# Rescheduling of the per-tile side work (query projection, output projection, image-prompt softmax) across the five head-group steps of the attention loop, on the scalar, vector and tensor engines

A Trainium2 kernel in raw Bass, reviewed for correctness before it was run.

## The reference

~~~python
import numpy as np
import jax
import jax.numpy as jnp
def _softmax(x, axis=-1):
    return jax.nn.softmax(x, axis=axis)
def _gelu(x):
    return jax.nn.gelu(x, approximate=True)
def _silu(x):
    return jax.nn.silu(x)
def _sigmoid(x):
    return jax.nn.sigmoid(x)
def _layernorm(x, axis=-1, eps=1e-05):
    m = jnp.mean(x, axis=axis, keepdims=True)
    v = jnp.var(x, axis=axis, keepdims=True)
    return (x - m) / jnp.sqrt(v + eps)
def _scatter_add(tgt, idx, src, axis=0):
    return tgt.at[idx].add(src)
def _segment_sum(src, seg, n):
    return jax.ops.segment_sum(src, seg, n)
kernel_name = 'mk_xattn_seq_d1_seqx_r2_40f633'
def setup_inputs(seed: int=0):
    np.random.seed(seed)
    _w = jnp.asarray
    def _rec_inputs():
        import jax
        import jax.numpy as jnp
        _rk = jax.random.key(seed)
        x = -0.000719 + 1.001 * jax.random.normal(jax.random.fold_in(_rk, 1), (2, 2048, 640), jnp.float32)
        _lenS = 2048 - jax.random.randint(jax.random.fold_in(_rk, 7), (2,), 0, max(1, 2048 // 4) + 1, jnp.int32)
        _lenS2 = 154 - jax.random.randint(jax.random.fold_in(_rk, 8), (2,), 0, max(1, 154 // 4) + 1, jnp.int32)
        _ctx_2048P = jax.random.normal(jax.random.fold_in(_rk, 11), (2, 16, 1024), jnp.float32)
        _ctx_2048c = jax.random.dirichlet(jax.random.fold_in(_rk, 511), 0.3 * jnp.ones((16,), jnp.float32), (2, 154))
        _ctx_2048t = jnp.einsum('bsk,bkd->bsd', _ctx_2048c, _ctx_2048P)
        _ctx_2048t = _ctx_2048t * jax.lax.rsqrt(jnp.mean(jnp.square(_ctx_2048t)) + 1e-12) * 0.953939
        ctx_2048 = 0.00257118 + 0.99863 * (_ctx_2048t + 0.3 * jax.random.normal(jax.random.fold_in(_rk, 611), (2, 154, 1024), jnp.float32))
        fside_S_0 = jax.random.uniform(jax.random.fold_in(_rk, 12), (2048,), jnp.float32, 0.0, 0.999706)
        return (x, ctx_2048, fside_S_0)
    x, ctx_2048, fside_S_0 = _rec_inputs()
    def _L0_xattn_setup():
        import jax, jax.numpy as jnp
        import numpy as np
        HEADS = 20
        NUM_TOKENS = 4
        IP_SCALE = 1.0
        SEM_SCALE = 0.5
        RESCALE = 1.0
        EPS = 1e-12
        def _l2norm(x, axis=-1):
            n = jnp.sqrt(jnp.sum(x * x, axis=axis, keepdims=True))
            return x / jnp.maximum(n, EPS)
        key = jax.random.key(seed)
        ks = jax.random.split(key, 10)
        B, S, C = (2, 512, 640)
        T, E = (81, 1024)
        inp = {'hidden_states': jax.random.normal(ks[0], (B, S, C), jnp.float32), 'encoder_hidden_states': jax.random.normal(ks[1], (B, T, E), jnp.float32), 'spatial_mask': jax.random.uniform(ks[2], (S,), jnp.float32), 'W_q': jax.random.normal(ks[3], (C, C), jnp.float32) * C ** (-0.5), 'W_k': jax.random.normal(ks[4], (E, C), jnp.float32) * E ** (-0.5), 'W_v': jax.random.normal(ks[5], (E, C), jnp.float32) * E ** (-0.5), 'W_k_ip': jax.random.normal(ks[6], (E, C), jnp.float32) * E ** (-0.5), 'W_v_ip': jax.random.normal(ks[7], (E, C), jnp.float32) * E ** (-0.5), 'W_out': jax.random.normal(ks[8], (C, C), jnp.float32) * C ** (-0.5), 'b_out': jnp.zeros((C,), jnp.float32)}
        return inp
    _L0_xattn_all = _L0_xattn_setup()
    _L0_xattn_in = {k: v for k, v in _L0_xattn_all.items() if k in ('W_q', 'W_k', 'W_v', 'W_k_ip', 'W_v_ip', 'W_out', 'b_out')}
    del _L0_xattn_all
    return {'x': x, 'ctx_2048': ctx_2048, 'fside_S_0': fside_S_0, 'L0_xattn_W_q': _L0_xattn_in['W_q'], 'L0_xattn_W_k': _L0_xattn_in['W_k'], 'L0_xattn_W_v': _L0_xattn_in['W_v'], 'L0_xattn_W_k_ip': _L0_xattn_in['W_k_ip'], 'L0_xattn_W_v_ip': _L0_xattn_in['W_v_ip'], 'L0_xattn_W_out': _L0_xattn_in['W_out'], 'L0_xattn_b_out': _L0_xattn_in['b_out']}
def reference(x, ctx_2048, fside_S_0, L0_xattn_W_q, L0_xattn_W_k, L0_xattn_W_v, L0_xattn_W_k_ip, L0_xattn_W_v_ip, L0_xattn_W_out, L0_xattn_b_out):
    import jax
    import jax.numpy as jnp
    def _L0_xattn_ref(hidden_states, encoder_hidden_states, spatial_mask, W_q, W_k, W_v, W_k_ip, W_v_ip, W_out, b_out):
        import jax, jax.numpy as jnp
        import numpy as np
        HEADS = 20
        NUM_TOKENS = 4
        IP_SCALE = 1.0
        SEM_SCALE = 0.5
        RESCALE = 1.0
        EPS = 1e-12
        def _l2norm(x, axis=-1):
            n = jnp.sqrt(jnp.sum(x * x, axis=axis, keepdims=True))
            return x / jnp.maximum(n, EPS)
        B, S, C = hidden_states.shape
        H = HEADS
        Dh = C // H
        attn_scale = Dh ** (-0.5)
        residual = hidden_states
        text_ehs = encoder_hidden_states[:, :-NUM_TOKENS]
        ip_ehs = encoder_hidden_states[:, -NUM_TOKENS:]
        def heads(x):
            return x.reshape(B, -1, H, Dh).transpose(0, 2, 1, 3)
        q = heads(hidden_states @ W_q)
        k_t = heads(text_ehs @ W_k)
        v_t = heads(text_ehs @ W_v)
        scores_t = jnp.einsum('bhsd,bhtd->bhst', q, k_t) * attn_scale
        probs_t = jax.nn.softmax(scores_t, axis=-1)
        text_out = jnp.einsum('bhst,bhtd->bhsd', probs_t, v_t)
        text_out = text_out.transpose(0, 2, 1, 3).reshape(B, S, C)
        k_ip = heads(ip_ehs @ W_k_ip)
        v_ip = heads(ip_ehs @ W_v_ip)
        attn_scores = jnp.einsum('bhsd,bhnd->bhsn', q, k_ip) * attn_scale
        qsem = jnp.einsum('bhst,bte->bhse', probs_t, text_ehs)
        qsem = _l2norm(qsem)
        ip_n = _l2norm(ip_ehs)
        sem = jnp.einsum('bhse,bne->bhsn', qsem, ip_n)
        sem = jax.lax.stop_gradient(sem)
        fused = attn_scores + SEM_SCALE * sem
        probs_ip = jax.nn.softmax(fused, axis=-1)
        probs_ip = probs_ip * spatial_mask[None, None, :, None]
        ip_out = jnp.einsum('bhsn,bhnd->bhsd', probs_ip, v_ip)
        ip_out = ip_out.transpose(0, 2, 1, 3).reshape(B, S, C)
        out = text_out + IP_SCALE * ip_out
        out = out @ W_out + b_out
        out = out + residual
        return out / RESCALE
    x = _L0_xattn_ref(x, ctx_2048, fside_S_0, L0_xattn_W_q, L0_xattn_W_k, L0_xattn_W_v, L0_xattn_W_k_ip, L0_xattn_W_v_ip, L0_xattn_W_out, L0_xattn_b_out)
    return x
_drawn_inputs = setup_inputs
def setup_inputs(seed=0):
    import zlib
    import numpy as np
    out = dict(_drawn_inputs(seed))
    spreads = {'L0_xattn_b_out': (0.0, 0.1)}
    factors = {}
    for name, (base, spread) in spreads.items():
        noise = np.random.default_rng([zlib.crc32(name.encode()), seed]).standard_normal(out[name].shape)
        drawn = base * np.exp(spread * noise) if base else spread * noise
        out[name] = jnp.asarray(drawn.astype(out[name].dtype))
    for name, factor in factors.items():
        out[name] = (out[name] * factor).astype(out[name].dtype)
    return out
~~~

## The kernel before

This version passed the check below.

Parts that the change does not touch are left out, as marked.

~~~python
from contextlib import ExitStack
import concourse.bass as bass
from concourse import mybir
F32 = mybir.dt.float32
F16 = mybir.dt.float16
ACT = mybir.ActivationFunctionType
ALU = mybir.AluOpType
AX_X = mybir.AxisListType.X
P = 128
HEADS = 20
NIP = 4
EPS = 1e-12
SEM_SCALE = 0.5
BANK_B, BANK_T, BANK_N, BANK_M = 0, 2, 4, 6
def repeated(ap, axis, n):
    shape = list(ap.shape)
    shape[axis] = n
    return ap.broadcast_to(shape)
def xattn_program(nc, x, ctx, mask, w_q, w_k, w_v, w_k_ip, w_v_ip, w_out, b_out, out):
    B, S, C = x.shape
    TA, E = ctx.shape[1:]
    T = TA - NIP
    TR = T - P
    D = C // HEADS
    SCALE = float(D) ** -0.5
    CC = C // P
    EC = E // P
    HG = P // D
    NG = HEADS // HG
    NPR = HEADS // 2
    TPB = S // P
    NT = B * TPB
    HALF = C // 2
    NHN = HEADS * NIP
    W = D + NIP + 1 + T
    W_A, W_Z, W_G = D, D + NIP, D + NIP + 1
    WR = W_G + TR
    HI, LO = 0, 1
    assert D == 32 and NG == CC == 5 and 0 < TR <= D and TA * 2 <= 512 and W * 2 <= 512
    C_REST = B * P
    C_IP = C_REST + B * 32
    C_IPN = C_IP + B * NIP
    C_ALL = C_IPN + B * NIP
    x_t = x.rearrange("b (t p) c -> (b t) p c", p=P)
    out_t = out.rearrange("b (t p) c -> (b t) p c", p=P)
    with ExitStack() as stack:
        def sb(name, shape, dt=F32):
            return stack.enter_context(nc.sbuf_tensor(name, shape, dt))
        def sem(name):
            return stack.enter_context(nc.semaphore(name))
        ps = stack.enter_context(nc.psum_tensor("ps", [P, 8, 512], F32))
# ... lines 52 to 56 left out
        p_up = sb("p_up", [P, 1])
        wq_hl = sb("wq_hl", [P, 2, CC, C], F16)
        wo_hl = sb("wo_hl", [P, 2, CC, C], F16)
        wv_hl = sb("wv_hl", [P, 2, B, C], F16)
        mask_sb = sb("mask_sb", [P, TPB])
        bias_sb = sb("bias_sb", [P, C])
        k_tab = sb("k_tab", [P, B, HG, NG, TA], F16)
        t_main = sb("t_main", [P, 2, B, HEADS, W], F16)
        t_rest = sb("t_rest", [P, 2, B, NPR, 2, WR], F16)
        x_in = sb("x_in", [P, 2, C])
        fac = sb("fac", [P, 32])
        mx = sb("mx", [P, 16])
        AREA = 29200
        area = sb("area", [P, AREA])
        cut = [0]
        def part(rows, *dims, dt=F32):
            n = 1
            for d in dims:
                n *= d
            words = n if dt == F32 else (n + 1) // 2
            view = area[0:rows, cut[0]:cut[0] + words]
            cut[0] += words
# ... lines 79 to 94 left out
        mask_rows = part(TPB, P)
        vip_blk = part(P, B, CC * (NHN // CC + NHN))
        w_stage = part(P, 2, EC, C)
        wq_sb = part(P, CC, C)
        wo_sb = part(P, CC, C)
        k_nat = part(P, 2, B, NG, TA, dt=F16)
        g_nat = part(P, 2, B, W - D + 1, dt=F16)
# ... lines 102 to 108 left out
        rT = part(P, 2, 2, P, dt=F16)
        stats = part(P, 2, HEADS, W_G)
        text = part(P, HEADS, D)
        oT = part(P, 2, CC + 1, P, dt=F16)
        x_res = part(P, 2, C)
        y = part(P, 2, C)
        x_hat = part(P, C)
        x_junk = part(P, C)
        xT = part(P, 2, CC, P, dt=F16)
        q_hl = part(P, 2, CC * P, dt=F16)
        q_stack = part(P, 2, HG, NG * P, dt=F16)
        x_sq = part(P, 2)
        x_sqg = part(P, 2)
        x_rn = part(P, 2)
        row_n = part(P, 2)
        row_c = part(P, 2)
        s_max = part(P, 2, HG)
        s_bias = part(P, 2, HG)
        ege = part(P, 2, HEADS)
        ip_score = part(P, 2, HEADS, NIP)
        z_inv = part(P, HEADS)
        z_rho = part(P, HEADS)
        z_sq = part(P, HEADS)
        n_sq = part(P, HEADS)
        n_inv = part(P, HEADS)
        sem_raw = part(P, HEADS, NIP)
        fused = part(P, HEADS, NIP)
        f_max = part(P, HEADS)
        f_diff = part(P, HEADS, NIP)
        e_ip = part(P, HEADS, NIP)
        ip_sum = part(P, HEADS)
        ip_inv = part(P, HEADS)
        ip_w = part(P, HEADS)
        p_ip = part(P, P)
        (R_CTX, R_WK, R_WKI, R_WV, R_WVI, R_WQ, R_WO, KF, KIF, VF, AF, GF, G2F, WQF, WOF, C1, C2,
         RHO, WVF, YM, GSC, R_WVJ, SCR0, SCR1, SCR2, N_WVJ) = range(26)
        (N_CTX, N_WK, N_WKI, N_WV, N_WVI, N_WQ, N_WO, M0) = range(8)
        def F(k):
            return fac[:, k:k + 1]
        def N(k):
            return mx[:, k:k + 1]
        ld_ctx, ld_ip, ld_k, ld_v, ld_kip, ld_vip, ld_q, ld_out, ld_small = (
            sem(f"ld_{n}") for n in ("ctx", "ip", "k", "v", "kip", "vip", "q", "out", "small"))
        ident_ready, zeroed, half_ready, ident_zero, ip_sq_ready, ip_guard, ip_rn_ready, ip_nrm_ready = (
            sem(n) for n in ("ident_ready", "zeroed", "half_ready", "ident_zero", "ip_sq_ready",
                             "ip_guard", "ip_rn_ready", "ip_nrm_ready"))
        part_max, all_max, fac_link, fac_ready = (
            sem(n) for n in ("part_max", "all_max", "fac_link", "fac_ready"))
        job_done, job_act, job_dve = sem("job_done"), sem("job_act"), sem("job_dve")
        wsplit_hi, wsplit_lo, k_stacked, tables_ready = (
            sem(n) for n in ("wsplit_hi", "wsplit_lo", "k_stacked", "tables_ready"))
        ld_x = [sem("ld_x0"), sem("ld_x1")]
        ld_qs = [sem("ld_qs0"), sem("ld_qs1")]
        ld_res = [sem("ld_res0"), sem("ld_res1")]
        st_y = [sem("st_y0"), sem("st_y1")]
        xsq_ready, xsq_guard, xrn_ready, xhat_ready, rown_ready, rowc_ready = (
            sem(n) for n in ("xsq_ready", "xsq_guard", "xrn_ready", "xhat_ready", "rown_ready", "rowc_ready"))
        xT_psum, xT_hi, xT_lo, q_psum, q_hi, q_lo = (
            sem(n) for n in ("xT_psum", "xT_hi", "xT_lo", "q_psum", "q_hi", "q_lo"))
        scores, max_ready, bias_ready, e_ready, rest_scaled, rest_hi, rest_lo = (
            sem(n) for n in ("scores", "max_ready", "bias_ready", "e_ready", "rest_scaled", "rest_hi",
                             "rest_lo"))
        eT_psum, rT_psum, eT_hi, eT_lo, rT_ready, prod, stats_ready, dots = (
            sem(n) for n in ("eT_psum", "rT_psum", "eT_hi", "eT_lo", "rT_ready", "prod", "stats_ready", "dots"))
        z_link, z_ready, text_ready, nsq_ready, ninv_ready, chain = (
            sem(n) for n in ("z_link", "z_ready", "text_ready", "nsq_ready", "ninv_ready", "chain"))
        diff_ready, eip_ready, ipw_ready, pip_ready, pip_zero = (
            sem(n) for n in ("diff_ready", "eip_ready", "ipw_ready", "pip_ready", "pip_zero"))
        oT_psum, oT_hi, oT_lo, y_psum, y_ready, res_ready = (
            sem(n) for n in ("oT_psum", "oT_hi", "oT_lo", "y_psum", "y_ready", "res_ready"))
        block = stack.enter_context(nc.Block())
        jobs = [("ctxT", c, 0, "act" if c % 2 else "dve") for c in range(EC)]
        jobs += [("kT", g, 0, "both") for g in range(NG)]
        jobs += [("v", b, h, "both") for b in range(B) for h in range(2)]
        jobs += [("v_rest", h, 0, "both") for h in range(2)]
        jobs += [("kip", 0, 0, "both")]
        jobs += [("g", b, 0, "both") for b in range(B)] + [("g_rest", 0, 0, "both")]
        jobs += [("mask", 0, 0, "act"), ("vip", 0, 0, "act")]
        jobs += [("wv", b, h, "both") for b in range(B) for h in range(2)]
        def job_at(kind):
            return [k for k, j in enumerate(jobs) if j[0] == kind]
        def by_act(k):
            return sum(j[3] in ("act", "both") for j in jobs[:k + 1])
        def by_dve(k):
            return sum(j[3] in ("dve", "both") for j in jobs[:k + 1])
        def emptied(eng, k):
            if jobs[k][3] == "act":
                eng.wait_ge(job_act, by_act(k))
            else:
                eng.wait_ge(job_dve, by_dve(k))
        def prepared(eng):
# ... lines 200 to 205 left out
        NP, PPB = NT // 2, TPB // 2
        SEGMENTS = []
# ... lines 208 to 210 left out
        def tiles(eng):
            for lo, hi, b in SEGMENTS:
                if hi - lo == 1:
                    for u in range(2):
                        yield lo * 2 + u, u, b, lo == b * PPB
                else:
                    with eng.Fori(lo, hi) as pair:
                        for u in range(2):
                            yield pair * 2 + u, u, b, False
        def known(n):
            return isinstance(n, int)
        def before(n, k):
            return known(n) and n < k
        def loads_ahead(n):
            return not known(n) or n + 2 < NT
        @block.sync
        def _(sp):
# ... lines 228 to 267 left out
            for n, u, _b, _f in tiles(sp):
# ... lines 269 to 277 left out
                if not before(n, 2):
                    sp.wait_ge(y_ready, n - 1)
                    sp.dma_start(out_t[n - 2], y[:, u, :]).then_inc(st_y[u], 16)
            sp.wait_ge(y_ready, NT - 2)
            sp.dma_start(x_res[:, 1, :], x_t[NT - 1]).then_inc(ld_res[1], 16)
            for n in (NT - 2, NT - 1):
                sp.wait_ge(y_ready, n + 1)
                sp.dma_start(out_t[n], y[:, n % 2, :]).then_inc(st_y[n % 2], 16)
            for k in range(2):
                sp.wait_ge(st_y[k], 16 * NT // 2)
        @block.gpsimd
        def _(pool):
# ... lines 290 to 350 left out
            def split_rest(i, g):
# ... lines 352 to 355 left out
                if not (known(i) and i < 1):
                    pool.wait_ge(rT_psum, i)
                nc.gpsimd.tensor_tensor(rest_up, src, up, ALU.mult).then_inc(rest_scaled, 1)
                nc.gpsimd.tensor_tensor(e_rest[:, :, HI], src, up, ALU.mult).then_inc(rest_hi, 1)
                pool.wait_ge(rest_scaled, i + 1)
                pool.wait_ge(rest_hi, i + 1)
# ... lines 362 to 432 left out
        FACTORS = {"kT": 1, "v": 2, "v_rest": 2, "kip": 5, "g": 1, "g_rest": 1, "wv": 6}
        X_UP, Q_DOWN, P_UP = 2.0 ** 10, 2.0 ** -8, 2.0 ** 14
        @block.scalar
        def _(act):
# ... lines 437 to 456 left out
            def row_squares(n, u):
                act.wait_ge(ld_x[u], (n - u + 2) * 8)
                if not before(n, 1):
                    act.wait_ge(xsq_guard, n)
                nc.scalar.activation(x_junk, x_in[:, u, :], ACT.Square, accum_out=x_sq[:, u:u + 1]
                                     ).then_inc(xsq_ready, 1)
            def x_high(n):
                act.wait_ge(xT_psum, n + 1)
                if not before(n, 1):
                    act.wait_ge(q_psum, n)
                copy(xT[:, HI], ps_m[:, 0:C].rearrange("p (c s) -> p c s", c=CC), X_UP
                     ).then_inc(xT_hi, 1)
            def q_high(n, u):
                act.wait_ge(q_psum, n + 1)
                if not before(n, 1):
                    act.wait_ge(ld_qs[1 - u], (n + u) * 128)
                copy(q_hl[:, HI, :], ps_m[:, 0:C], Q_DOWN).then_inc(q_hi, 1)
            def e_high(i, par):
                act.wait_ge(eT_psum, i + 1)
                if not (known(i) and i < 2):
                    act.wait_ge(prod, i - 1)
                copy(eT[:, par, HI, :], ps[:, BANK_T, :], P_UP).then_inc(eT_hi, 1)
            def copy_rest(i, par):
                act.wait_ge(rT_psum, i + 1)
                copy(rT[:, par].rearrange("p a s -> p (a s)"),
                     ps[:, BANK_T + 1, 0:P].bitcast(F16)).then_inc(rT_ready, 1)
            def copy_stats(i, g, u):
# ... lines 484 to 486 left out
                copy(dst, src[:, :, :, 0:W_G]).then_inc(stats_ready, 1)
            def exps(i, par, g, u):
                act.wait_ge(bias_ready, i + 1)
                if not (known(i) and i < NG):
                    act.wait_ge(dots, i - NG + 1)
                for j in range(HG):
                    src = ps[:, BANK_B + j // 2, (j % 2) * TA:(j % 2) * TA + T]
                    last = nc.scalar.activation(e[:, g, j, :], src, ACT.Exp, bias=s_bias[:, par, j:j + 1],
                                                scale=row_c[:, u:u + 1])
                last.then_inc(e_ready, 1)
            def exp_ip(n):
                act.wait_ge(diff_ready, n + 1)
                nc.scalar.activation(e_ip, f_diff, ACT.Exp).then_inc(eip_ready, 1)
            def out_high(n):
                act.wait_ge(oT_psum, n + 1)
                if not before(n, 1):
                    act.wait_ge(y_psum, 2 * n)
                copy(oT[:, HI], ps_m[:, 0:C + P].rearrange("p (c s) -> p c s", c=CC + 1)
                     ).then_inc(oT_hi, 1)
            for n in range(2):
                row_squares(n, n)
            for n in range(2):
                x_high(n)
                q_high(n, n)
            exps(0, 0, 0, 0)
            for n, u, _b, _f in tiles(act):
                for g in range(NG):
                    i = n * NG + g
                    par = (u * NG + g) % 2
                    if g == 4 and not before(n, 1):
                        exp_ip(n - 1)
                    e_high(i, par)
                    if g == 0 and not before(n, 2):
                        out_high(n - 2)
                    if not (known(i) and i == NT * NG - 1):
                        exps(i + 1, 1 - par, (g + 1) % NG, u if g < NG - 1 else 1 - u)
                    if g == 4 and loads_ahead(n):
                        q_high(n + 2, u)
                    copy_rest(i, par)
                    if g == 2 and loads_ahead(n):
                        x_high(n + 2)
                    if not (known(i) and i < 1):
                        copy_stats(i - 1, (g - 1) % NG, u if g >= 1 else 1 - u)
                    if g == 0 and loads_ahead(n):
                        row_squares(n + 2, u)
            copy_stats(NT * NG - 1, NG - 1, 1)
            out_high(NT - 2)
            exp_ip(NT - 1)
            out_high(NT - 1)
        @block.vector
        def _(dve):
            def ts(o, i, s1, s2=None, op0=ALU.mult, op1=None):
                if s2 is None:
                    return nc.vector.tensor_scalar(o, i, s1, None, op0)
                return nc.vector.tensor_scalar(o, i, s1, s2, op0, op1 or ALU.mult)
            def low_part(o, i, f, high):
                return nc.vector.scalar_tensor_tensor(out=o, in0=i, scalar=f, in1=high, op0=ALU.mult,
                                                      op1=ALU.subtract)
            links = [0]
            def link(ins):
                links[0] += 1
                ins.then_inc(fac_link, 1)
                dve.wait_ge(fac_link, links[0])
            def largest(dst, src):
                return nc.vector.tensor_reduce(dst, src, axis=AX_X, op=ALU.max, apply_absolute_value=True)
            def magnitude(m, k, src, r):
                if src is not None:
# ... lines 554 to 556 left out
                link(ts(N(m), N(m), 1e-15, op0=ALU.max))
                link(nc.vector.reciprocal(F(r), N(m)))
            dve.wait_ge(ld_ip, 16 * B)
            nc.vector.tensor_tensor_reduce(out=ip_nrm, in0=ip_raw, in1=ip_raw, scale=1.0,
                                           scalar=0.0, op0=ALU.mult, op1=ALU.add,
                                           accum_out=ip_sq).then_inc(ip_sq_ready, 1)
            dve.wait_ge(ip_sq_ready, 1)
            ts(ip_sqg, ip_sq, EPS * EPS, op0=ALU.max).then_inc(ip_guard, 1)
            link(nc.vector.memset(fac[:, SCR0:SCR2 + 1], 0.0))
            dve.wait_ge(ld_ctx, 32 * B)
            link(largest(fac[0:P, SCR0:SCR0 + 1], ctx_main.rearrange("p a n -> p (a n)")))
# ... lines 568 to 622 left out
            for k in range(len(jobs)):
# ... lines 624 to 626 left out
                if kind == "mask":
                    dve.wait_ge(job_dve, by_dve(k))
                    dve.wait_ge(zeroed, 6)
                    for hl in range(2):
                        for b in range(B):
                            src = g_nat[:, hl, b:b + 1, 0:W - D]
                            nc.vector.tensor_copy(t_main[:, hl, b, :, D:W], repeated(src, 1, HEADS))
                            for q in range(4):
                                rows, r = slice(32 * q, 32 * q + TR), slice(32 * b, 32 * b + TR)
                                vr = v_rest[r, hl, :].rearrange("p (n h d) -> p n h d", h=2, d=D)
                                nc.vector.tensor_copy(t_rest[rows, hl, b, :, q % 2, 0:D], vr[:, :, q % 2, :])
                                last = nc.vector.tensor_copy(
                                    t_rest[rows, hl, b, :, q % 2, D:WR],
                                    repeated(g_rest[r, hl:hl + 1, 0:WR - D], 1, NPR))
# ... lines 641 to 644 left out
                if who == "both":
                    dve.wait_ge(job_act, by_act(k))
                    dve.wait_ge(fac_ready, FACTORS[kind])
                empty(k, None, low_part, nc.vector.tensor_copy
                      ).then_inc(job_dve, 1)
            prepared(dve)
            def row_factors(n, u):
                dve.wait_ge(xrn_ready, n + 1)
                if not before(n, 2):
                    dve.wait_ge(e_ready, (n - 1) * NG)
                nc.vector.reciprocal(row_n[:, u:u + 1], x_rn[:, u:u + 1]).then_inc(rown_ready, 1)
                dve.wait_ge(rown_ready, n + 1)
                ts(row_c[:, u:u + 1], row_n[:, u:u + 1], F(C1)).then_inc(rowc_ready, 1)
            def x_low(n):
                dve.wait_ge(xT_hi, n + 1)
                low_part(xT[:, LO], ps_m[:, 0:C].rearrange("p (c s) -> p c s", c=CC), X_UP, xT[:, HI]
                         ).then_inc(xT_lo, 1)
            def q_low(n):
                dve.wait_ge(q_hi, n + 1)
                low_part(q_hl[:, LO, :], ps_m[:, 0:C], Q_DOWN, q_hl[:, HI, :]).then_inc(q_lo, 1)
            def maxima(i, par, g, u):
                dve.wait_ge(scores, i + 1)
                src = ps[:, BANK_B:BANK_B + 2, 0:2 * TA].rearrange("p b (h t) -> p b h t", h=2)
                nc.vector.tensor_reduce(s_max[:, par, :].rearrange("p (b h) -> p b h", b=2),
                                        src[:, :, :, 0:T], axis=AX_X, op=ALU.max).then_inc(max_ready, 1)
                ts(ip_score[:, u, g * HG:(g + 1) * HG, :].rearrange("p (b h) n -> p b h n", b=2),
                   src[:, :, :, T:TA], row_n[:, u:u + 1], F(C2))
                dve.wait_ge(max_ready, i + 1)
                ts(s_bias[:, par, :], s_max[:, par, :], row_c[:, u:u + 1], -1.0).then_inc(bias_ready, 1)
            def e_low(i, par):
                dve.wait_ge(eT_hi, i + 1)
                low_part(eT[:, par, LO, :], ps[:, BANK_T, :], P_UP, eT[:, par, HI, :]).then_inc(eT_lo, 1)
            def group_dots(i, g, u):
                dve.wait_ge(prod, i + 1)
                for j in range(HG):
                    lo = (j % 2) * W + W_G
                    last = nc.vector.tensor_tensor_reduce(
                        out=e[:, g, j, :], in0=ps[:, BANK_N + j // 2, lo:lo + T], in1=e[:, g, j, :],
                        scale=1.0, scalar=0.0, op0=ALU.mult, op1=ALU.add,
                        accum_out=ege[:, u, g * HG + j:g * HG + j + 1])
                last.then_inc(dots, 1)
            CH = 6
            def tail_a(n, u):
                z = stats[:, u, :, W_Z]
                dve.wait_ge(stats_ready, (n + 1) * NG)
                if not before(n, 1):
                    dve.wait_ge(text_ready, n)
                nc.vector.tensor_tensor(z_sq, z, z, ALU.mult).then_inc(chain, 1)
                nc.vector.reciprocal(z_inv, z).then_inc(z_link, 1)
                dve.wait_ge(chain, n * CH + 1)
                dve.wait_ge(dots, (n + 1) * NG)
                nc.vector.scalar_tensor_tensor(out=n_sq, in0=z_sq, scalar=F(GSC), in1=ege[:, u, :],
                                               op0=ALU.mult, op1=ALU.max).then_inc(nsq_ready, 1)
                dve.wait_ge(z_link, n + 1)
                ts(z_rho, z_inv, F(RHO)).then_inc(z_ready, 1)
            def tail_b(n, u):
                dve.wait_ge(ninv_ready, n + 1)
                nc.vector.tensor_tensor(sem_raw, stats[:, u, :, W_A:W_Z],
                                        repeated(n_inv.rearrange("p (h a) -> p h a", a=1), 2, NIP), ALU.mult
                                        ).then_inc(chain, 1)
                dve.wait_ge(chain, n * CH + 2)
                nc.vector.scalar_tensor_tensor(out=fused, in0=sem_raw, scalar=SEM_SCALE * 2.0 ** -14,
                                               in1=ip_score[:, u], op0=ALU.mult, op1=ALU.add
                                               ).then_inc(chain, 1)
                dve.wait_ge(chain, n * CH + 3)
                nc.vector.tensor_reduce(f_max, fused, axis=AX_X, op=ALU.max).then_inc(chain, 1)
                dve.wait_ge(chain, n * CH + 4)
                nc.vector.tensor_tensor(f_diff, fused, repeated(f_max.rearrange("p (h a) -> p h a", a=1), 2, NIP),
                                        ALU.subtract).then_inc(diff_ready, 1)
            def tail_c(n, col):
                dve.wait_ge(eip_ready, n + 1)
                nc.vector.reduce_sum(ip_sum, e_ip, AX_X).then_inc(chain, 1)
                dve.wait_ge(chain, n * CH + 5)
                nc.vector.reciprocal(ip_inv, ip_sum).then_inc(chain, 1)
                dve.wait_ge(chain, n * CH + 6)
                ts(ip_w, ip_inv, mask_sb[:, col], P_UP).then_inc(ipw_ready, 1)
                dve.wait_ge(ipw_ready, n + 1)
                if not before(n, 1):
                    dve.wait_ge(oT_psum, n)
                nc.vector.tensor_tensor(
                    p_ip[:, 0:NHN].rearrange("p (h n) -> p h n", n=NIP), e_ip,
                    repeated(ip_w.rearrange("p (h a) -> p h a", a=1), 2, NIP), ALU.mult
                ).then_inc(pip_ready, 1)
            def out_low(n):
                dve.wait_ge(oT_hi, n + 1)
                nc.vector.tensor_tensor(oT[:, LO], ps_m[:, 0:C + P].rearrange("p (c s) -> p c s", c=CC + 1),
                                        oT[:, HI], ALU.subtract).then_inc(oT_lo, 1)
            def add_residual(n, u):
                dve.wait_ge(y_psum, 2 * (n + 1))
                dve.wait_ge(res_ready, n + 1)
                if not before(n, 2):
                    dve.wait_ge(st_y[u], (n - u) * 8)
                nc.vector.scalar_tensor_tensor(
                    out=y[:, u, :].rearrange("p (b n) -> p b n", b=2), in0=ps[:, BANK_M:BANK_M + 2, 0:HALF],
                    scalar=F(YM), in1=x_res[:, u, :].rearrange("p (b n) -> p b n", b=2),
                    op0=ALU.mult, op1=ALU.add).then_inc(y_ready, 1)
            dve.wait_ge(pip_zero, 1)
            for n in range(2):
                row_factors(n, n)
            for n in range(2):
                x_low(n)
                q_low(n)
            dve.wait_ge(rowc_ready, 2)
            maxima(0, 0, 0, 0)
            for n, u, b, _f in tiles(dve):
                for g in range(NG):
                    i = n * NG + g
                    par = (u * NG + g) % 2
                    if not (known(i) and i == NT * NG - 1):
                        if g == NG - 1:
                            dve.wait_ge(rowc_ready, n + 2)
                        maxima(i + 1, 1 - par, (g + 1) % NG, u if g < NG - 1 else 1 - u)
                    if g == 2 and not before(n, 2):
                        add_residual(n - 2, u)
                    if g == 3 and loads_ahead(n):
                        x_low(n + 2)
                    e_low(i, par)
                    if g == 0 and not before(n, 2):
                        out_low(n - 2)
                    if g == 4 and loads_ahead(n):
                        row_factors(n + 2, u)
                        q_low(n + 2)
                    if not (known(i) and i < 1):
                        group_dots(i - 1, (g - 1) % NG, u if g >= 1 else 1 - u)
                    if g == 1 and not before(n, 1):
                        tail_a(n - 1, 1 - u)
                    if g == 3 and not before(n, 1):
                        tail_b(n - 1, 1 - u)
                    if g == 4 and not before(n, 1):
                        within = (n - 1) % TPB if known(n) else n - 1 - b * TPB
                        tail_c(n - 1, bass.ds(within, 1))
            n = NT - 1
            group_dots(NT * NG - 1, NG - 1, 1)
            out_low(n - 1)
            add_residual(n - 1, 0)
            tail_a(n, 1)
            tail_b(n, 1)
            tail_c(n, bass.ds(TPB - 1, 1))
            out_low(n)
            add_residual(n, 1)
        PASSES = ((HI, HI), (HI, LO), (LO, HI))
        @block.tensor
        def _(pe):
            pe.wait_ge(ident_ready, 2)
            pe.wait_ge(ld_ctx, 32 * B)
            def run_job(k):
                kind, a, h, _ = jobs[k]
                bank = ps[:, k % 4, :]
                if k >= 4:
                    emptied(pe, k - 4)
# ... lines 795 to 807 left out
                if kind == "wv":
                    pe.wait_ge(ld_out, 16)
                    emptied(pe, job_at("vip")[0])
                    for c in range(CC):
                        last = nc.tensor.matmul(bank[:, 0:HALF], vip_blk[:, a, c * NHN:c * NHN + P],
                                                wo_sb[:, c, h * HALF:(h + 1) * HALF],
                                                start=(c == 0), stop=(c == CC - 1))
                    return last
                if k == job_at("kT")[0]:
# ... lines 817 to 821 left out
                if kind in ("kip", "vip"):
                    slot = 0 if kind == "kip" else 1
                    for g in range(CC):
                        for c in range(EC):
                            last = nc.tensor.matmul(
# ... lines 827 to 830 left out
                for c in range(EC):
# ... lines 832 to 842 left out
                    elif kind == "v":
                        last = nc.tensor.matmul(bank[:, 0:HALF], ctxT[:, c, a * P:(a + 1) * P],
                                                w_stage[:, 1, c, h * HALF:(h + 1) * HALF],
                                                start=first, stop=stop)
                    else:
                        last = nc.tensor.matmul(bank[0:B * 32, 0:HALF], ctxT[:, c, C_REST:C_IP],
                                                w_stage[:, 1, c, a * HALF:(a + 1) * HALF],
                                                start=first, stop=stop)
                return last
            def transpose_x(n):
# ... lines 853 to 855 left out
                last.then_inc(xT_psum, 1)
            def queries(n, chunks):
                if 0 in chunks:
                    pe.wait_ge(xT_lo, n + 1)
# ... lines 860 to 876 left out
            def transpose_out(n):
# ... lines 878 to 881 left out
                nc.tensor.transpose(ps_m[:, C:C + P], p_ip, ident[:]).then_inc(oT_psum, 1)
            def output_product(n, h, b):
                cols = slice(h * HALF, (h + 1) * HALF)
                dst = ps[:, BANK_M + h, 0:HALF]
                for o_part, w_part in PASSES:
                    if h == 0 and (o_part, w_part) == PASSES[0]:
                        pe.wait_ge(oT_lo, n + 1)
                    for c in range(CC):
                        nc.tensor.matmul(dst, oT[:, o_part, c, :], wo_hl[:, w_part, c, cols],
                                         start=((o_part, w_part) == PASSES[0] and c == 0), stop=False)
                    last = nc.tensor.matmul(dst, oT[:, o_part, CC, :], wv_hl[:, w_part, b, cols],
                                            start=False, stop=((o_part, w_part) == PASSES[-1]))
                last.then_inc(y_psum, 1)
            def main_product(i, par, g, b):
                pe.wait_ge(eT_hi, i + 1)
                pe.wait_ge(rT_ready, i + 1)
                if not (known(i) and i < 1):
                    pe.wait_ge(stats_ready, i)
                for pr in range(2):
                    for e_part, t_part in PASSES:
                        if pr == 0 and e_part == LO:
                            pe.wait_ge(eT_lo, i + 1)
                        for hh in range(2):
                            j = 2 * pr + hh
                            nc.tensor.matmul(ps[:, BANK_N + pr, hh * W:(hh + 1) * W],
                                             eT[:, par, e_part, j * P:(j + 1) * P],
                                             t_main[:, t_part, b, g * HG + j, :],
                                             start=(hh == 0 and (e_part, t_part) == PASSES[0]), stop=False,
                                             skip_group_check=True)
                    dst = ps[:, BANK_N + pr, 0:2 * W].rearrange("p (h w) -> p h w", h=2)[:, :, 0:WR]
                    for t_part in range(2):
                        last = nc.tensor.matmul(dst, rT[:, par, pr, :], t_rest[:, t_part, b, 2 * g + pr],
                                                start=False, stop=(t_part == 1), skip_group_check=True)
                last.then_inc(prod, 1)
            def transpose_main(i, g):
                if not (known(i) and i < 1):
                    pe.wait_ge(eT_lo, i)
                for j in range(HG):
# ... lines 920 to 931 left out
            for n in range(2):
                if n:
                    pe.wait_ge(q_lo, n)
                transpose_x(n)
                queries(n, range(CC))
            pe.wait_ge(ld_qs[0], 256)
            pe.wait_ge(q_lo, 2)
            group_scores(0, 0, 0, 0)
            for n, u, b, first_pair in tiles(pe):
                for g in range(NG):
                    i = n * NG + g
                    par = (u * NG + g) % 2
                    pe.wait_ge(e_ready, i + 1)
                    if not (known(i) and i == NT * NG - 1):
                        nb = b
                        if g == NG - 1:
                            pe.wait_ge(ld_qs[1 - u], (n + u + 2) * 128)
                            if known(n):
                                nb = (n + 1) // TPB
                        group_scores(i + 1, (g + 1) % NG, u if g < NG - 1 else 1 - u, nb)
                    transpose_main(i, g)
                    if g == 0 and not before(n, 2):
                        if known(n) and n + 1 >= NT:
                            pe.wait_ge(y_ready, n - 2)
                        else:
                            pe.wait_ge(q_lo, n + 2)
                        transpose_out(n - 2)
                    if g == 4 and loads_ahead(n):
                        queries(n + 2, (3, 4))
                    if not (known(i) and i < 1):
                        pb = b - 1 if first_pair and b and u == 0 and g == 0 else b
                        main_product(i - 1, 1 - par, (g - 1) % NG, pb)
                    transpose_rest(i)
                    if g < 2 and not before(n, 2):
                        pb = b - 1 if first_pair and b else b
                        output_product(n - 2, g, pb)
                    if g == 2 and loads_ahead(n):
                        if not before(n, 2):
                            pe.wait_ge(y_ready, n - 1)
                        elif n == 1:
                            pe.wait_ge(q_lo, 3)
                        transpose_x(n + 2)
                    if g == 3 and loads_ahead(n):
                        queries(n + 2, (0, 1, 2))
            main_product(NT * NG - 1, 1, NG - 1, B - 1)
            for n in (NT - 2, NT - 1):
                pe.wait_ge(y_ready, n)
                transpose_out(n)
                output_product(n, 0, B - 1)
                output_product(n, 1, B - 1)
_INS = ["x", "ctx_2048", "fside_S_0", "L0_xattn_W_q", "L0_xattn_W_k", "L0_xattn_W_v",
        "L0_xattn_W_k_ip", "L0_xattn_W_v_ip", "L0_xattn_W_out", "L0_xattn_b_out"]
def kernel(**inputs):
    import numpy as np
    import concourse.bacc as bacc
    from concourse.bass_utils import run_bass_kernel_spmd
    nc = bacc.Bacc("TRN2", target_bir_lowering=False, num_devices=1)
    arrays, args = {}, []
    for name in _INS:
        a = np.ascontiguousarray(inputs[name])
        arrays[f"in_{name}"] = a
        args.append(nc.dram_tensor(f"in_{name}", a.shape, mybir.dt.from_np(a.dtype),
                                   kind="ExternalInput").ap())
    shape = tuple(inputs["x"].shape)
    out = nc.dram_tensor("out", shape, F32, kind="ExternalOutput").ap()
# ... lines 997 to 1000 left out
~~~

## The change

The side jobs of each tile move so that the main product and the rest transposes run first in every group step. The query evacuation moves to the start of the next tile, the output transposes to the end of step 0, and the output product to steps 1 and 2. The x transpose and the query projection follow in steps 3 and 4. The image-prompt softmax now runs after the next tile's scores begin, so the scores of the finished tile are first copied into a new buffer `ip_kept`, guarded by its own semaphore.

~~~diff
--- before.py
+++ after.py
@@ -125,8 +125,9 @@
         s_max = part(P, 2, HG)
         s_bias = part(P, 2, HG)
         ege = part(P, 2, HEADS)
         ip_score = part(P, 2, HEADS, NIP)
+        ip_kept = part(P, HEADS, NIP)
         z_inv = part(P, HEADS)
         z_rho = part(P, HEADS)
         z_sq = part(P, HEADS)
         n_sq = part(P, HEADS)
@@ -171,8 +172,9 @@
         eT_psum, rT_psum, eT_hi, eT_lo, rT_ready, prod, stats_ready, dots = (
             sem(n) for n in ("eT_psum", "rT_psum", "eT_hi", "eT_lo", "rT_ready", "prod", "stats_ready", "dots"))
         z_link, z_ready, text_ready, nsq_ready, ninv_ready, chain = (
             sem(n) for n in ("z_link", "z_ready", "text_ready", "nsq_ready", "ninv_ready", "chain"))
+        ip_kept_ready = sem("ip_kept_ready")
         diff_ready, eip_ready, ipw_ready, pip_ready, pip_zero = (
             sem(n) for n in ("diff_ready", "eip_ready", "ipw_ready", "pip_ready", "pip_zero"))
         oT_psum, oT_hi, oT_lo, y_psum, y_ready, res_ready = (
             sem(n) for n in ("oT_psum", "oT_hi", "oT_lo", "y_psum", "y_ready", "res_ready"))
@@ -512,24 +514,24 @@
             for n, u, _b, _f in tiles(act):
                 for g in range(NG):
                     i = n * NG + g
                     par = (u * NG + g) % 2
-                    if g == 4 and not before(n, 1):
-                        exp_ip(n - 1)
+                    if g == 0 and not before(n, 1) and not (known(n) and n + 1 >= NT):
+                        q_high(n + 1, 1 - u)
+                    if g == 1 and not before(n, 2):
+                        out_high(n - 2)
+                    if g == 4 and loads_ahead(n):
+                        x_high(n + 2)
                     e_high(i, par)
-                    if g == 0 and not before(n, 2):
-                        out_high(n - 2)
                     if not (known(i) and i == NT * NG - 1):
                         exps(i + 1, 1 - par, (g + 1) % NG, u if g < NG - 1 else 1 - u)
-                    if g == 4 and loads_ahead(n):
-                        q_high(n + 2, u)
                     copy_rest(i, par)
-                    if g == 2 and loads_ahead(n):
-                        x_high(n + 2)
                     if not (known(i) and i < 1):
                         copy_stats(i - 1, (g - 1) % NG, u if g >= 1 else 1 - u)
                     if g == 0 and loads_ahead(n):
                         row_squares(n + 2, u)
+                    if g == 4 and not before(n, 1):
+                        exp_ip(n - 1)
             copy_stats(NT * NG - 1, NG - 1, 1)
             out_high(NT - 2)
             exp_ip(NT - 1)
             out_high(NT - 1)
@@ -689,8 +691,9 @@
                 dve.wait_ge(stats_ready, (n + 1) * NG)
                 if not before(n, 1):
                     dve.wait_ge(text_ready, n)
                 nc.vector.tensor_tensor(z_sq, z, z, ALU.mult).then_inc(chain, 1)
+                nc.vector.tensor_copy(ip_kept, ip_score[:, u]).then_inc(ip_kept_ready, 1)
                 nc.vector.reciprocal(z_inv, z).then_inc(z_link, 1)
                 dve.wait_ge(chain, n * CH + 1)
                 dve.wait_ge(dots, (n + 1) * NG)
                 nc.vector.scalar_tensor_tensor(out=n_sq, in0=z_sq, scalar=F(GSC), in1=ege[:, u, :],
@@ -702,10 +705,11 @@
                 nc.vector.tensor_tensor(sem_raw, stats[:, u, :, W_A:W_Z],
                                         repeated(n_inv.rearrange("p (h a) -> p h a", a=1), 2, NIP), ALU.mult
                                         ).then_inc(chain, 1)
                 dve.wait_ge(chain, n * CH + 2)
+                dve.wait_ge(ip_kept_ready, n + 1)
                 nc.vector.scalar_tensor_tensor(out=fused, in0=sem_raw, scalar=SEM_SCALE * 2.0 ** -14,
-                                               in1=ip_score[:, u], op0=ALU.mult, op1=ALU.add
+                                               in1=ip_kept, op0=ALU.mult, op1=ALU.add
                                                ).then_inc(chain, 1)
                 dve.wait_ge(chain, n * CH + 3)
                 nc.vector.tensor_reduce(f_max, fused, axis=AX_X, op=ALU.max).then_inc(chain, 1)
                 dve.wait_ge(chain, n * CH + 4)
@@ -753,27 +757,28 @@
                     if not (known(i) and i == NT * NG - 1):
                         if g == NG - 1:
                             dve.wait_ge(rowc_ready, n + 2)
                         maxima(i + 1, 1 - par, (g + 1) % NG, u if g < NG - 1 else 1 - u)
-                    if g == 2 and not before(n, 2):
+                    if g == 0 and not before(n, 1) and not (known(n) and n + 1 >= NT):
+                        q_low(n + 1)
+                    if g == 1 and not before(n, 2):
+                        out_low(n - 2)
+                    if g == 3 and not before(n, 2):
                         add_residual(n - 2, u)
-                    if g == 3 and loads_ahead(n):
+                    if g == 4 and loads_ahead(n):
                         x_low(n + 2)
                     e_low(i, par)
-                    if g == 0 and not before(n, 2):
-                        out_low(n - 2)
-                    if g == 4 and loads_ahead(n):
-                        row_factors(n + 2, u)
-                        q_low(n + 2)
+                    if g == 1 and not before(n, 1):
+                        tail_a(n - 1, 1 - u)
+                    if g == 4 and not before(n, 1):
+                        tail_b(n - 1, 1 - u)
                     if not (known(i) and i < 1):
                         group_dots(i - 1, (g - 1) % NG, u if g >= 1 else 1 - u)
-                    if g == 1 and not before(n, 1):
-                        tail_a(n - 1, 1 - u)
-                    if g == 3 and not before(n, 1):
-                        tail_b(n - 1, 1 - u)
                     if g == 4 and not before(n, 1):
                         within = (n - 1) % TPB if known(n) else n - 1 - b * TPB
                         tail_c(n - 1, bass.ds(within, 1))
+                    if g == 4 and loads_ahead(n):
+                        row_factors(n + 2, u)
             n = NT - 1
             group_dots(NT * NG - 1, NG - 1, 1)
             out_low(n - 1)
             add_residual(n - 1, 0)
@@ -949,31 +954,28 @@
                             if known(n):
                                 nb = (n + 1) // TPB
                         group_scores(i + 1, (g + 1) % NG, u if g < NG - 1 else 1 - u, nb)
                     transpose_main(i, g)
+                    if not (known(i) and i < 1):
+                        pb = b - 1 if first_pair and b and u == 0 and g == 0 else b
+                        main_product(i - 1, 1 - par, (g - 1) % NG, pb)
+                    transpose_rest(i)
                     if g == 0 and not before(n, 2):
                         if known(n) and n + 1 >= NT:
                             pe.wait_ge(y_ready, n - 2)
                         else:
                             pe.wait_ge(q_lo, n + 2)
                         transpose_out(n - 2)
-                    if g == 4 and loads_ahead(n):
-                        queries(n + 2, (3, 4))
-                    if not (known(i) and i < 1):
-                        pb = b - 1 if first_pair and b and u == 0 and g == 0 else b
-                        main_product(i - 1, 1 - par, (g - 1) % NG, pb)
-                    transpose_rest(i)
-                    if g < 2 and not before(n, 2):
-                        pb = b - 1 if first_pair and b else b
-                        output_product(n - 2, g, pb)
-                    if g == 2 and loads_ahead(n):
+                    if g in (1, 2) and not before(n, 2):
+                        output_product(n - 2, g - 1, b - 1 if first_pair and b else b)
+                    if g == 3 and loads_ahead(n):
                         if not before(n, 2):
                             pe.wait_ge(y_ready, n - 1)
                         elif n == 1:
                             pe.wait_ge(q_lo, 3)
                         transpose_x(n + 2)
-                    if g == 3 and loads_ahead(n):
-                        queries(n + 2, (0, 1, 2))
+                    if g == 4 and loads_ahead(n):
+                        queries(n + 2, range(CC))
             main_product(NT * NG - 1, 1, NG - 1, B - 1)
             for n in (NT - 2, NT - 1):
                 pe.wait_ge(y_ready, n)
                 transpose_out(n)
~~~

## The check

The check is the build for the chip, then a run in the instruction-level simulator with its race detector on. The run must end, and the outputs must be finite and agree with the reference within bounds. The ways it can end:

A. it passes
B. a data race: two accesses to the same memory (SBUF, PSUM or DRAM) that nothing orders, a PSUM bank conflict among them
C. a semaphore race: a wait that different increments can meet, or an increment or clear that is not ordered with a wait and can change what the wait sees
D. deadlock or hang: instructions wait on each other for ever, whether the build finds the cycle, the simulator stops, or the run times out
E. NaN or inf turns up in an output or on the way
F. wrong values: finite, but they differ from the reference by more than the check allows
G. a read of memory that was never written or still holds another tile's data, or an access out of bounds
H. the build refuses the kernel: no space, an operand or instruction that the hardware rules do not allow, or a check of the builder such as low-precision accumulation
I. the chip stops the program with an error

## The review, before the run

Sizes: NT = 32, NG = 5, TPB = 16. Tiles alternate in parity u.

**PSUM banks 6 and 7 (`ps_m`).** Order of use in tile n:
- Step 0: `transpose_out(n-2)` waits `q_lo >= n+2`, which is `q_low(n+1)` in DVE step 0. Its matmuls ran in PE step 4 of tile n-1.
- Step 1: `out_high`, then `out_low` after `oT_hi`. `output_product` waits `oT_lo`.
- Step 3: `add_residual(n-2)` raises `y_ready` to n-1, and `transpose_x(n+2)` waits for it.
- Step 4: `x_high`, `x_low`, then `queries` after `xT_lo`.

Every change of owner has a wait. At the edges:
- n=0 rests on the prologue's `q_lo` 2.
- n=1 waits `q_lo` 3, given in tile 1 step 0.
- n=2 needs `q_lo` 4, given in tile 2 step 0.
- n=31 waits `y_ready` 29, given in tile 30 step 3.

**Query buffers.** `q_high(n+1, 1-u)` starts at n=1 and stops before n=31, so tiles 2 to 31 are each evacuated once after the two in the prologue. Its wait on `ld_qs` is for tile n's complete stacking. PE needs tile n+1's stack at step 4; `q_low(n+1)` in step 0 releases that DMA.

**`ip_score` and `ip_kept`.** At step 4 `maxima` overwrites group 0 of parity 1-u, before `tail_b(n-1)` now runs. The copy in `tail_a` is at step 1, after the last write in tile n-1 step 3. `tail_b` waits `ip_kept_ready >= n'+1`, and there is one increment per tile, 32 in all. The next copy follows the `chain` waits of the previous `tail_b`.

**`stats`.** `tail_b(n-1)` reads parity 1-u one step later than before. ACT first rewrites that parity in tile n+1 step 1, after `main_product`, which needs `eT_lo` from a DVE instruction after `tail_b`. The text read on Pool should be closed by `transpose_out`, still ahead of that product on PE.

**Cycles at step 4.** DVE runs `maxima`, `x_low`, `e_low`, `tail_b`, `group_dots`, `tail_c`, `row_factors`. ACT runs `x_high`, `e_high`, `exps`, `copy_rest`, `copy_stats`, `exp_ip`. `exp_ip` needs `tail_b`, and `tail_c` needs `exp_ip`. If `copy_stats` also waits on `dots`, `group_dots` stands before `tail_c`. There is no cycle.

**Cycles at step 1.** `tail_a` needs `dots` and `stats_ready` at 5n, both given in step 0. `out_low` needs the transposes at the end of PE step 0.

**Other reuse.**
- `p_ip`: `tail_c(n-1)` waits `oT_psum >= n-1`.
- `oT`: `out_high` waits `y_psum`.
- `row_n` and `row_c`: `row_factors(n+2)` waits `e_ready` at 5(n+1), and the other parity is in use.
- `chain` still advances six per tile in the same order.
- `output_product(n-2, g-1, ...)` gives halves 0 and 1 with the same batch choice as before.

**Space.** `ip_kept` takes 80 words. The visible main-loop buffers are far below 29200, assuming the unseen lines reset `cut`. One more semaphore is harmless.

**Least trusted: the unchanged sync and Pool streams, partly unseen.** `q_lo` for tile n+2 now arrives in tile n+1 step 0 instead of tile n step 4. If SP waits on it before other loads, those loads slip. `x_in(n+2)` must precede its own stacking, or the old version would have hung. If it now follows `q_low(n+1)`, DVE reaches that before ACT's `row_squares(n+2)` blocks anything it needs. A residual load placed behind the stacking, with Pool waiting on it inside the same tile before step 4's `split_rest`, could hang. The y stores slip too, but `add_residual` needs that slot only two tiles later.

Numerics are unchanged: the same operations on the same values.

Chances: A 0.84, B 0.05, C 0.01, D 0.06, E 0.005, F 0.02, G 0.005, H 0.01, I 0.

Forecast: A

## The result

The version passed the check.

## An earlier try

An earlier version of this change gave wrong values:

~~~text
output 0 (2, 2048, 640): relative error 8.573e-02 (under 2e-2 is asked for); farthest at (0, 91, 626): 1.0840882062911987 for 2.2433860301971436
~~~

From that version to this one:

~~~diff
--- before.py
+++ after.py
@@ -120,18 +120,19 @@
         x_sq = part(P, 2)
         x_sqg = part(P, 2)
         x_rn = part(P, 2)
         row_n = part(P, 2)
         row_c = part(P, 2)
         s_max = part(P, 2, HG)
         s_bias = part(P, 2, HG)
         ege = part(P, 2, HEADS)
         ip_score = part(P, 2, HEADS, NIP)
+        ip_kept = part(P, HEADS, NIP)
         z_inv = part(P, HEADS)
         z_rho = part(P, HEADS)
         z_sq = part(P, HEADS)
         n_sq = part(P, HEADS)
         n_inv = part(P, HEADS)
         sem_raw = part(P, HEADS, NIP)
         fused = part(P, HEADS, NIP)
         f_max = part(P, HEADS)
         f_diff = part(P, HEADS, NIP)
@@ -166,18 +167,19 @@
         xT_psum, xT_hi, xT_lo, q_psum, q_hi, q_lo = (
             sem(n) for n in ("xT_psum", "xT_hi", "xT_lo", "q_psum", "q_hi", "q_lo"))
         scores, max_ready, bias_ready, e_ready, rest_scaled, rest_hi, rest_lo = (
             sem(n) for n in ("scores", "max_ready", "bias_ready", "e_ready", "rest_scaled", "rest_hi",
                              "rest_lo"))
         eT_psum, rT_psum, eT_hi, eT_lo, rT_ready, prod, stats_ready, dots = (
             sem(n) for n in ("eT_psum", "rT_psum", "eT_hi", "eT_lo", "rT_ready", "prod", "stats_ready", "dots"))
         z_link, z_ready, text_ready, nsq_ready, ninv_ready, chain = (
             sem(n) for n in ("z_link", "z_ready", "text_ready", "nsq_ready", "ninv_ready", "chain"))
+        ip_kept_ready = sem("ip_kept_ready")
         diff_ready, eip_ready, ipw_ready, pip_ready, pip_zero = (
             sem(n) for n in ("diff_ready", "eip_ready", "ipw_ready", "pip_ready", "pip_zero"))
         oT_psum, oT_hi, oT_lo, y_psum, y_ready, res_ready = (
             sem(n) for n in ("oT_psum", "oT_hi", "oT_lo", "y_psum", "y_ready", "res_ready"))
         block = stack.enter_context(nc.Block())
         jobs = [("ctxT", c, 0, "act" if c % 2 else "dve") for c in range(EC)]
         jobs += [("kT", g, 0, "both") for g in range(NG)]
         jobs += [("v", b, h, "both") for b in range(B) for h in range(2)]
         jobs += [("v_rest", h, 0, "both") for h in range(2)]
@@ -684,33 +686,35 @@
                         accum_out=ege[:, u, g * HG + j:g * HG + j + 1])
                 last.then_inc(dots, 1)
             CH = 6
             def tail_a(n, u):
                 z = stats[:, u, :, W_Z]
                 dve.wait_ge(stats_ready, (n + 1) * NG)
                 if not before(n, 1):
                     dve.wait_ge(text_ready, n)
                 nc.vector.tensor_tensor(z_sq, z, z, ALU.mult).then_inc(chain, 1)
+                nc.vector.tensor_copy(ip_kept, ip_score[:, u]).then_inc(ip_kept_ready, 1)
                 nc.vector.reciprocal(z_inv, z).then_inc(z_link, 1)
                 dve.wait_ge(chain, n * CH + 1)
                 dve.wait_ge(dots, (n + 1) * NG)
                 nc.vector.scalar_tensor_tensor(out=n_sq, in0=z_sq, scalar=F(GSC), in1=ege[:, u, :],
                                                op0=ALU.mult, op1=ALU.max).then_inc(nsq_ready, 1)
                 dve.wait_ge(z_link, n + 1)
                 ts(z_rho, z_inv, F(RHO)).then_inc(z_ready, 1)
             def tail_b(n, u):
                 dve.wait_ge(ninv_ready, n + 1)
                 nc.vector.tensor_tensor(sem_raw, stats[:, u, :, W_A:W_Z],
                                         repeated(n_inv.rearrange("p (h a) -> p h a", a=1), 2, NIP), ALU.mult
                                         ).then_inc(chain, 1)
                 dve.wait_ge(chain, n * CH + 2)
+                dve.wait_ge(ip_kept_ready, n + 1)
                 nc.vector.scalar_tensor_tensor(out=fused, in0=sem_raw, scalar=SEM_SCALE * 2.0 ** -14,
-                                               in1=ip_score[:, u], op0=ALU.mult, op1=ALU.add
+                                               in1=ip_kept, op0=ALU.mult, op1=ALU.add
                                                ).then_inc(chain, 1)
                 dve.wait_ge(chain, n * CH + 3)
                 nc.vector.tensor_reduce(f_max, fused, axis=AX_X, op=ALU.max).then_inc(chain, 1)
                 dve.wait_ge(chain, n * CH + 4)
                 nc.vector.tensor_tensor(f_diff, fused, repeated(f_max.rearrange("p (h a) -> p h a", a=1), 2, NIP),
                                         ALU.subtract).then_inc(diff_ready, 1)
             def tail_c(n, col):
                 dve.wait_ge(eip_ready, n + 1)
                 nc.vector.reduce_sum(ip_sum, e_ip, AX_X).then_inc(chain, 1)
~~~

## Which parts matter

Each of these was run through the same check:

- the change without its part at lines 532 to 693 (from `copy_stats(NT * NG - 1, NG - 1, 1)`) of the kernel before: deadlocked ("DeadlockException: Deadlock detected! / simulate(): machine quiescent with 53 timeline(s) still parked — deadlock: /   core 0 I-1477: parked on SemWait { wait: SyncWait { sync_type: semaphore, id: 162, ant_name: Some("dots"), wait_mode: sem_ge_imm, wait_value: Some(9), wait_reg: None }, receive_overhead_ns: 8 }")
- the change without its part at lines 706 to 772 (from `nc.vector.scalar_tensor_tensor(out=fused, in0=sem_raw, scalar=SEM_SCAL`) of the kernel before: deadlocked ("DeadlockException: Deadlock detected! / simulate(): machine quiescent with 24 timeline(s) still parked — deadlock: /   core 0 I-1387: parked on SemWait { wait: SyncWait { sync_type: semaphore, id: 162, ant_name: Some("dots"), wait_mode: sem_ge_imm, wait_value: Some(3), wait_reg: None }, receive_overhead_ns: 8 }")

## Why

**`ip_score`: the place an earlier try got wrong.** In tile n, step 4, the DVE stream first calls `maxima(i + 1, 1 - par, (g + 1) % NG, u if g < NG - 1 else 1 - u)`. There it writes heads 0 to 3 of `ip_score` at parity 1-u for tile n+1. `tail_b(n - 1, 1 - u)` used to run in step 3, before that write; the change puts it in step 4, after it.

The earlier try had the new order but still read `ip_score[:, u]`. It came out finite and wrong, with a relative error of 8.573e-02. The first four heads of tile n-1 took the scores of tile n+1. Both accesses are in program order on one engine, and that try was reported as wrong values, not as a race.

The only difference from that try is the copy, with its buffer, its semaphore and wait, and the read of it in `tail_b`. `nc.vector.tensor_copy(ip_kept, ip_score[:, u])` runs in `tail_a`, in step 1. The last write of that parity was in step 3 of tile n-1 and the next is in step 4 of tile n. `dve.wait_ge(ip_kept_ready, n + 1)` orders the read after the copy. `dve.wait_ge(chain, n * CH + 3)` shows the read finished before a later copy overwrites the buffer.

**The increment of `ip_kept_ready`.** The first run with a part left out lacks two insertions: the copy with its increment, and the `exp_ip` at the end of step 4. It stopped with a wait for `dots` at 9.

After tile 1, step 3, `dots` is 8. In step 4, `tail_b(0)` stands before `group_dots(8)` and waits for `ip_kept_ready` at 1, so `dots` stays at 8. A missing `exp_ip` alone would let DVE pass `group_dots(8)` and stop at `tail_c`. So the missing increment explains the printed wait. The waiter fits `copy_stats(8)` in ACT's step 4, but that wait would be in lines left out.

**`x_low` against `x_high`.** The second run keeps the old DVE loop order, apart from an extra `row_factors`, and the old read of `ip_score` in `tail_b`, beside the new ACT and PE orders. It stopped at `dots` 3, which can be counted in tile 0:
- DVE step 3 runs `x_low(2)` before `group_dots(2)`, and `x_low(2)` waits for `xT_hi` at 3.
- ACT gives that in `x_high(2)`, at the start of its step 4, after `copy_stats(2)` at the end of its step 3.
- If `copy_stats(2)` waits for `dots` at 3, it waits for `group_dots(2)`, and the cycle closes.

`exps(7)` would also wait for `dots` at 3, but it needs a `bias_ready` value that DVE cannot have reached. In the passing version `x_low(n + 2)` is in step 4. `group_dots` of step 3 is then already done, so ACT can reach `x_high`.

**Step 4's last pair.** On DVE `group_dots` stands before `tail_c`; on ACT `copy_stats` stands before `exp_ip`. With that same inferred wait, `tail_c` ahead of `group_dots` would close a cycle: `tail_c` needs `exp_ip`, which stands behind `copy_stats`. Not run.

**Banks 6 and 7.** Each user waits for the one before:
- `transpose_out(n-2)` waits for `q_lo` at n+2, given by `q_low(n+1)`; in the last tile it waits for `y_ready` at n-2 instead.
- `output_product` waits for `oT_lo`.
- `transpose_x(n+2)` waits for `y_ready` at n-1, given by `add_residual(n-2)`.
- `queries` waits for `xT_lo`.

The edge `elif n == 1` with `q_lo` 3 is met by `q_low(2)` in tile 1, step 0. Without it the order would rest on `transpose_main(8)`, which waits for `eT_lo` at 8, given by `e_low(7)` after `q_low(2)` on DVE. Not run.

**Not settled.** The sync and Pool streams are partly left out; only the pass speaks for them. No run removes the `ip_kept_ready` wait alone, or the PE reordering alone. No timing is shown, so whether the new order is faster is open.

## On a chip

The Trainium skill's PSUM page says two engines on one bank and quadrant at once raise an error and may return wrong data; the waits in the code keep the users of banks 6 and 7 apart where they are printed, but no chip run is shown. Its VectorE page says a same-engine read-after-write is not safe by order alone, though one intervening instruction removed the hazard in its measurements; the `ip_score` write in `maxima` carries no increment of its own, but many Vector instructions and waits stand between it and the copy.

## The review in hindsight

The forecast was right. The deciding step was the one on `ip_score` and `ip_kept`: "At step 4 `maxima` overwrites group 0 of parity 1-u, before `tail_b(n-1)` now runs", followed by dating the copy to step 1 and counting one increment per tile. The earlier try confirms that exact hazard.

The conclusion of "Cycles at step 4" was right, but its check was short. It lists the order of each engine and states "There is no cycle", but never places `x_low` in step 4 against ACT's `copy_stats` in step 3. The second run with a part left out, which kept the old DVE order as a whole, deadlocked, and the count above puts the cycle in tile 0 at `x_low` one step earlier. The `dots` wait in `copy_stats` was handled as an "if", which was fair, since those lines are left out; both deadlock messages fit it. The worry about the sync and Pool streams was marked as resting on unseen lines and did not come true.

## What to carry to other kernels

When a consumer moves later in a software pipeline, find the next write to its double-buffered operand. Here one step put the read behind the write for the tile two later on the same engine, which gave wrong values until a snapshot was taken earlier. When work moves between steps on several in-order engines, move the matching stages together and place each waiter and giver in its own stream: leaving the Vector loop in its old order deadlocked in the first tile. A new semaphore needs its increment counted on every trip, since leaving out the part that held it also deadlocked.
